# A change to a kernel

A Trainium2 kernel in raw Bass. Each change is traced through the code before it is run; then its result is given, and at the end why.

## The inputs

The reference program's inputs, by name, type and shape:

~~~text
x: float32 [384, 1024]
src: int32 [12288]
dst: int32 [12288]
edge_type_5: int32 [12288]
L0_gnn_edge_type_weights: float32 [4]
L0_gnn_wq: float32 [1024, 1024]
L0_gnn_bq: float32 [1024]
L0_gnn_wk: float32 [1024, 1024]
L0_gnn_bk: float32 [1024]
L0_gnn_wv: float32 [1024, 1024]
L0_gnn_bv: float32 [1024]
L0_gnn_wiq: float32 [1024, 1024]
L0_gnn_biq: float32 [1024]
L0_gnn_wik: float32 [1024, 1024]
L0_gnn_bik: float32 [1024]
L0_gnn_wiv: float32 [1024, 1024]
L0_gnn_biv: float32 [1024]
L0_gnn_wo: float32 [1024, 1024]
L0_gnn_bo: float32 [1024]
L0_mix_wq: float32 [1024, 1024]
L0_mix_wk: float32 [1024, 1024]
L0_mix_wv: float32 [1024, 1024]
L0_mix_wo: float32 [1024, 1024]
L0_mix_bo: float32 [1024]
L0_ffn_expert_sel: float32 [32, 1024]
L0_ffn_keys: float32 [32, 1024, 512]
L0_ffn_values: float32 [32, 512, 1024]
~~~

## The kernel

This version passes the check below. Parts that the changes do not touch are left out, as marked.

~~~python
from contextlib import ExitStack
import concourse.bass as bass
from concourse import mybir
F32 = mybir.dt.float32
FR = mybir.dt.float32r
F16 = mybir.dt.float16
BF = mybir.dt.bfloat16
I32 = mybir.dt.int32
U32 = mybir.dt.uint32
ACT = mybir.ActivationFunctionType
ALU = mybir.AluOpType
AX_X = mybir.AxisListType.X
P = 128
N = 384
NT = N // P
D = 1024
DC = D // P
H = 16
HD = D // H
E = 12288
EC = E // P
LAYERS = EC // 2
GROUPS = [0, 3, 1, 4, 2, 5]
GROUP = 16
FAR_EDGE = 1048576.0
NE = 32
ES = 512
EF = ES // P
TOPK = 4
HALF = 512
# ... lines 31 to 42 left out
EPS_LN = 1e-5
EPS_MIX = 1e-6
RAW = 4
SUB = 4
# ... lines 47 to 51 left out
STEPS = PAIRS * NT
XRING = 19
BLOCK = 4
LEAD = 3
BIAS_PIECES = 4
# ... lines 57 to 63 stand in the diff
COLS = ["bq", "bk", "bv", "biq", "bik"]
CONSTS_AT = [("ident", P), ("after", P), ("ones", P), ("pair", P), ("iota", N), ("layer", EC), ("own", 2 * NT), ("first", NE)]
# ... lines 66 to 72 stand in the diff
    jobs, bank, signalled, sub, at = {}, 0, 0, 0, 0
    for n in names:
        base = n[:-1]
# ... lines 76 to 82 stand in the diff
        bank += banks
        signalled += banks - 1 if subs else banks
        sub += subs
        at += 1
    order = list(jobs)
    for k, n in enumerate(order):
        prev = ([m for m in order[:k] if jobs[m]["set"] == jobs[n]["set"]] or [None])[-1]
        jobs[n]["free"] = jobs[prev]["first"] + jobs[prev]["banks"] if prev else 0
        jobs[n]["bank_free"] = [jobs[prev]["first"] + min(b + 1, jobs[prev]["banks"]) if prev else 0 for b in range(4)]
    jobs["o0"]["set"], jobs["o1"]["set"] = 0, 1
    return jobs, order
def gps_layer_kernel(nc, x, edges, etw, W, cols, rows, selT, keys, values, C, xt_dram, out):
    jobs, order = plan_jobs()
    assert jobs["o1"]["sub_end"] == SUBS
    ctx = ExitStack()
    with ctx:
        def sb(name, shape, dt):
            return ctx.enter_context(nc.sbuf_tensor(name, shape, dt))
        def sem(name):
            return ctx.enter_context(nc.semaphore(name))
# ... lines 103 to 106 left out
        KB = 1024
# ... lines 108 to 111 left out
        WH_AT, WL_AT = RAW_AT + 32 * KB, RAW_AT + 48 * KB
        xnh, xnl = at("xnh", [P, DC, N], FR, A0), at("xnl", [P, DC, N], FR, A0 + 12 * KB)
        mah, mal = at("mah", [P, DC, N], FR, A1), at("mal", [P, DC, N], FR, A1 + 12 * KB)
        mbh, mbl = at("mbh", [P, DC, N], FR, A2), at("mbl", [P, DC, N], FR, A2 + 12 * KB)
        xn = at("xn", [P, NT, D], F32, F0)
        mq = at("mq", [P, DC, N], F32, F0)
        q2h, q2l = at("q2h", [P, DC, N], FR, F0), at("q2l", [P, DC, N], FR, F1)
        mk = at("mk", [P, NT, D], F32, F1)
        kvks = at("kvks", [P, DC, P + 2], F32, F1)
        mv = at("mv", [P, NT, DC, P + 1], F32, F2)
        v2 = at("v2", [P, NT, D], F32, F2)
# ... lines 123 to 129 left out
        key_t = at("key_t", [P, P], F32, A1 + 16 * KB)
# ... lines 131 to 133 left out
        wh = at("wh", [P, SUB, 2, HALF], FR, WH_AT)
        wl = at("wl", [P, SUB, 2, HALF], FR, WL_AT)
# ... lines 136 to 143 left out
        at_place, before = list(range(XRING)), {}
# ... lines 145 to 189 left out
        acc = sb("acc", [P, NT, D], F32)
# ... lines 191 to 194 left out
        call = sb("c_all", [P, sum(w for _, w in CONSTS_AT)], F32)
# ... lines 196 to 203 left out
        ident, after, ones = cst["ident"], cst["after"], cst["ones"]
        col = sb("col", [P, len(COLS), DC], F32)
        sel = sb("sel", [P, DC, NE], F32)
        ei = sb("ei", [P, 3, EC], I32)
        ef = sb("ef", [P, 4, EC], F32)
# ... lines 209 to 214 left out
        w4 = sb("w4", [P, 5, 4], F32)
        stats = sb("stats", [P, NT, 2, 6], F32)
        mv2 = sb("mv2", [P, NT, 4], F32)
        power = sb("power", [P, NT], F32)
# ... lines 219 to 223 left out
        banks = ctx.enter_context(nc.psum_tensor("ps", [P, 8, 512], F32))
        ps = [banks[:, b, :] for b in range(8)]
        x_halves = [banks[:, 2 + v, :].rearrange("p (c t) -> p c t", t=P) for v in range(2)]
        s_x = [sem(f"s_x{t}") for t in range(NT)]
        s_const = sem("s_const")
# ... lines 229 to 232 left out
        s_hi = sem("s_hi")
        s_lo = sem("s_lo")
        s_used = sem("s_used")
        s_bank = sem("s_bank")
        s_free = sem("s_free")
        s_ahi = sem("s_ahi")
        s_dch = sem("s_dch")
        s_ach = sem("s_ach")
        s_pch = sem("s_pch")
        s_seen = sem("s_seen")
        s_bias = sem("s_bias")
        s_xn = sem("s_xn")
        s_xn_a = sem("s_xn_a")
        s_var = sem("s_var")
        s_lo_first = sem("s_lo_first")
        s_root = sem("s_root")
        s_shift = sem("s_shift")
        s_spl = sem("s_spl")
        s_idx = sem("s_idx")
        s_ident = sem("s_ident")
        s_none = sem("s_none")
        s_weight = sem("s_weight")
# ... lines 255 to 257 left out
        s_key = sem("s_key")
# ... lines 259 to 261 left out
        s_keyt = sem("s_keyt")
        s_keyc = sem("s_keyc")
# ... lines 264 to 318 left out
        def nth_split(s):
            return s + 1
        def normed_by_dve(u):
            return u % 3 == 2
        def score_bank(u):
            return u % 4 if u < SLOW_BANKS else u % 6
# ... lines 325 to 330 stand in the diff
            act.wait_ge(s_m, u + 1)
            nc.scalar.activation(sm[:, u % RING, :], sm[:, u % RING, :], ACT.Exp, scale=-1.0, bias=mx[:, 1, u:u + 1],
                                 accum_out=mx[:, 2, u:u + 1]).then_inc(s_e, 1)
        def attention_act(act, split_out):
            def turned_even(hp, k):
# ... lines 336 to 339 left out
                nc.scalar.activation(pT[:, 2 * (hp % 2), :, k // 2 * P:(k // 2 + 1) * P],
                                     ps[turn_bank(u)][:, 0:N].rearrange("p (c n) -> p c n", n=P), ACT.Copy).then_inc(s_pt, 1)
            def pair_hi(hp):
                act.wait_ge(s_pv, hp + 1)
                nc.scalar.activation(mbh[:, hp, :], ps[7][:, 0:N], ACT.Copy).then_inc(s_oh_hi, 1)
# ... lines 345 to 369 left out
        def masked(dve, u):
# ... lines 371 to 373 left out
            nc.vector.tensor_tensor_reduce(out=sm[:, u % RING, :], in0=ps[score_bank(u)][:, 0:N], in1=mask[:, u // 2 % NT, :],
                                           scale=-float(HD) ** -0.5, scalar=3.0e38, op0=ALU.add, op1=ALU.min, accum_out=mx[:, 1, u:u + 1])\
# ... lines 376 to 514 left out
        def bank_filled(eng, j, b):
            if b == j["banks"] - 1 and j["sub_end"] > j["sub"]:
                eng.wait_ge(s_used, j["sub_end"])
            else:
                eng.wait_ge(s_bank, j["signals"] + b + 1)
        def split_early(name):
            k = order.index(name)
            return k + 1 == len(order) or jobs[order[k + 1]]["kind"] is not None
# ... lines 523 to 531 left out
            return 8 * s + 8 if s == 1 or 2 <= s < WHOLE - 1 else 4 if s == 0 else 8 * WHOLE - 4
        put_banks, end_banks = (6, 7, 4, 5, 6, 7), (6, 7, 0, 1, 6, 7)
        share_keys, share_values = [8 * WHOLE - 20 + n for n in (0, 1, 8, 9)], [8 * WHOLE - 8 + n for n in (0, 1, 4, 5)]
        turn_banks, part_banks, logit_banks = [(3, 7), (0, 1), (2, 3)], (4, 7, 4), (5, 7, 7)
# ... lines 536 to 550 stand in the diff
            def expert_chunks(src_ap, first_seat, c):
                e = [sp.value_load(slotx[0:1, q:q + 1], min_val=0, max_val=NE - 1) for q in (first_seat, first_seat + 1)]
                for half in range(2):
                    for side in range(2):
                        n = c + 2 * half + side
                        sp.wait_ge(s_spent, spent(n))
                        sp.dma_start(ring[at_place[n]], src_ap[bass.ds(e[side], 1), half].rearrange("a p k n -> p (a k) n"))\
# ... lines 558 to 560 left out
            for c, chunk in enumerate(ahead):
                if c < 2:
                    sp.wait_ge(s_lo, nth_split(2 * (CHUNKS - RAW + c) + 1))
                elif c == 2:
                    sp.wait_ge(s_t, 2 * STEPS - 10)
                elif c == 3:
                    sp.wait_ge(s_m, 2 * STEPS)
                elif c == 5:
                    sp.wait_ge(s_t, 2 * STEPS - 5)
                elif c == 6:
                    sp.wait_ge(s_t, 2 * STEPS)
                elif c == 7:
                    sp.wait_ge(s_pv, PAIRS)
                elif c in (11, 12):
                    sp.wait_ge(s_lo, nth_split(2 * (CHUNKS - RAW + c - 9) + 1))
                elif c == 17:
                    sp.wait_ge(s_rows01, 1)
                    for t in range(2):
                        sp.wait_ge(s_xtd[t], 16)
                elif c == 18:
                    sp.wait_ge(s_first, 2)
                    sp.wait_ge(s_xtd[2], 16)
                elif c == 13:
                    sp.wait_ge(s_used, SUBS - 2)
                elif c == 15:
                    sp.wait_ge(s_used, SUBS)
                elif c >= XRING:
                    sp.wait_ge(s_spent, spent(c))
                sp.dma_start(ring[at_place[c]], chunk).then_inc(s_ring[at_place[c]], 16)
            sp.wait_ge(s_slots, 1)
# ... lines 591 to 595 left out
            with sp.Fori(0, turns) as i:
                later = (i + 15) >> 4
                e = [sp.value_load(slotx[0:1, bass.ds(4 * i + LATE + q, 1)], min_val=0, max_val=NE - 1) for q in range(6)]
                for src_ap, half0, places, sides in ((keys, 0, share_keys, (2, 3)), (values, 2, share_values, (0, 1)), (values, 2, share_values, (2, 3))):
                    for half in range(2):
                        for q in sides:
# ... lines 602 to 604 left out
                            sp.wait_ge(s_spent, at_first + 4 * i + later * (in_turn - at_first))
                            sp.dma_start(ring[at_place[n]], src_ap[bass.ds(e[q], 1), half].rearrange("a p k n -> p (a k) n"))\
                                .then_inc(s_ring[at_place[n]], 16)
                for half in range(2):
                    for q in range(2):
                        n = share_keys[q] + 2 * half
                        sp.wait_ge(s_spent, 4 * WHOLE + half + 1 + 4 * i)
                        sp.dma_start(ring[at_place[n]], keys[bass.ds(e[4 + q], 1), half].rearrange("a p k n -> p (a k) n"))\
                            .then_inc(s_ring[at_place[n]], 16)
            for half in range(2):
                for q in range(2):
                    n = share_keys[q] + 2 * half
                    sp.wait_ge(s_ring[at_place[n]], ring_landed(n, turns))
            for v in range(2):
                for t in range(NT):
                    sp.wait_ge(s_add, 6 * (WHOLE - 1) + 6 * turns + 3 * v + t + 1)
                    cs = slice(v * HALF, (v + 1) * HALF)
                    sp.dma_start(out[t * P:(t + 1) * P, cs], acc[:, t, cs]).then_inc(s_out, 16)
            sp.wait_ge(s_out, 16 * 2 * NT)
        @block.gpsimd
# ... lines 625 to 630 stand in the diff
            nc.gpsimd.tensor_tensor(ef[:, 3, :], ef[:, 3, :], ef[:, 1, :], ALU.add).then_inc(s_key, 1)
            def rows_of_keys(k):
# ... lines 633 to 643 stand in the diff
            for m in range(2):
                for t in range(NT):
                    pool.dma_start(plane_rows[m][:, t, :], none[:, :]).then_inc(s_init, 16)
# ... lines 647 to 654 stand in the diff
            pool.wait_ge(s_bias, BIAS_PIECES)
            for t in range(NT):
                for cs in pieces:
                    nc.gpsimd.tensor_tensor(acc[:, t, cs], acc[:, t, cs], mbo_b[:, cs], ALU.add).then_inc(s_bias, 1)
            pool.wait_ge(s_init, 16 * 2 * NT)
            pool.wait_ge(s_weight, 1)
            for t in range(NT):
                nc.gpsimd.indirect_dma_start(plane[0], bass.IndirectOffsetOnAxis(diag[:, t:t + 1].bitcast(U32), 0), w4[:, 4, 3:4], None,
# ... lines 663 to 679 left out
            pool.wait_ge(s_free, jobs["mix2"]["first"] + jobs["mix2"]["banks"])
            for m, to in ((0, mask), (1, late)):
                pool.wait_ge(s_edge[m], 16 * (EC // 2))
# ... lines 683 to 697 left out
            pool.wait_ge(s_used, SUBS)
# ... lines 699 to 719 left out
            pool_wait(s_g[0], 16 * (WHOLE // 2))
            pool_wait(s_g[1], 16 * (WHOLE // 2) + 16 * turns)
        @block.scalar
        def _(act):
# ... lines 724 to 734 stand in the diff
                chain[0] += 1
                ins.then_inc(s_ach, 1)
                act.wait_ge(s_ach, chain[0])
            def split(upto):
                for s in range(done[0], min(upto, SUBS)):
                    c = s // 2
                    act.wait_ge(s_load[c % RAW], load_done(c))
                    if s >= SUB:
                        act.wait_ge(s_used, s - SUB + 1)
                    nc.scalar.activation(wh[:, s % SUB], raw[:, c % RAW, 2 * (s % 2):2 * (s % 2) + 2, :], ACT.Copy)\
                        .then_inc(s_hi, 1)
                done[0] = max(done[0], min(upto, SUBS))
            def bank_of(j, b):
                return ps[4 * j["set"] + b]
            colno = {n: k for k, n in enumerate(COLS)}
            bias_of = {"v": "bv", "q": "bq", "k": "bk", "q2": "biq", "k2": "bik"}
# ... lines 751 to 772 stand in the diff
                if name == "o1":
                    for to, what in ((after_h, after), (ones_h, ones), (iota_h, cst["iota"][:, 0:P])):
                        nc.scalar.activation(to, what, ACT.Copy).then_inc(s_half, 1)
                    nc.scalar.activation(rank_of_lane.rearrange("p (h a b) -> p h a b", h=P // SHARE, b=BLOCK),
                                         cst["iota"][:, 0:P].rearrange("p (h b a) -> p h a b", h=P // SHARE, b=BLOCK), ACT.Copy).then_inc(s_half, 1)
# ... lines 778 to 796 stand in the diff
                            act.wait_ge(s_idx, len(GROUPS))
                        o = 4 * oh_ + b
                        nc.scalar.activation(into[base][:, o, :], pb[:, 0:N], ACT.Identity,
                                             bias=col[:, colno[bias_of[base]], o:o + 1]).then_inc(s_ahi, 1)
                    elif base in ("mq", "mk"):
                        width = N if base == "mq" else HALF
                        bank_filled(act, j, b)
                        if len(elu_banks) >= 2:
                            act.wait_ge(s_free, elu_banks[-2] + 1)
                        t = etmp[:, len(elu_banks) % 2, 0:width]
                        link(nc.scalar.activation(t, pb[:, 0:width], ACT.Relu, scale=-1.0))
                        nc.scalar.activation(t, t, ACT.Exp, scale=-1.0).then_inc(s_ahi, 1)
                        elu_banks.append(j["first"] + b)
            def turned_rows(t, half):
                act.wait_ge(s_xtt, 2 * t + half + 1)
                nc.scalar.activation(xtT[:, 4 * half:4 * half + 4, t * P:(t + 1) * P],
                                     ps[turn_banks[t][half]][:, :].rearrange("p (c t) -> p c t", t=P), ACT.Copy).then_inc(s_xtc, 1)
            def parts_out(t):
                act.wait_ge(s_part, t + 1)
                nc.scalar.activation(parts[t][:, :], ps[part_banks[t]][:, 0:P], ACT.Copy).then_inc(s_parted, 1)
            def gate_exp(t):
                act.wait_ge(s_r, t + 1)
                nc.scalar.activation(gates[:, t, :], ps[logit_banks[t]][:, NE * (t % 2):NE * (t % 2) + NE], ACT.Exp, scale=-1.0).then_inc(s_ra, 1)
# ... lines 820 to 831 left out
            for half in range(2):
                act.wait_ge(s_first, half + 1)
                nc.scalar.activation(xgT[0][:, 4 * half:4 * half + 4, :], x_halves[half], ACT.Copy).then_inc(s_xa, 1)
# ... lines 835 to 894 left out
        def _(dve):
            chain = [0]
            def link(ins):
                chain[0] += 1
                ins.then_inc(s_dch, 1)
                dve.wait_ge(s_dch, chain[0])
            done = [0]
            units = [0]
            def same_keys(u):
# ... lines 904 to 906 left out
                for q in range(4 * c, 4 * c + 4):
                    g = GROUP * GROUPS[k] + q
                    link(nc.vector.scalar_tensor_tensor(junk[:, :], key_rows[k % 3][:, q * P:(q + 1) * P], ef[:, 3, g:g + 1],
                                                        after[:, :], ALU.is_equal, ALU.mult, accum_out=dup[:, g:g + 1]))
                if c == 3:
                    gs = slice(GROUP * GROUPS[k], GROUP * GROUPS[k] + GROUP)
                    nc.vector.scalar_tensor_tensor(idx[:, gs], dup[:, gs], FAR_EDGE, ef[:, 3, gs], ALU.mult, ALU.add).then_inc(s_idx, 1)
            def split(upto):
                for s in range(done[0], min(upto, SUBS)):
# ... lines 916 to 923 stand in the diff
            def row_stats(t, k):
                link(nc.vector.bn_stats(stats[:, t, k, :], acc[:, t, k * 512:(k + 1) * 512]))
            def norms(t0, t1, out_tile, done_sem, parts):
                for t in range(t0, t1):
                    link(nc.vector.bn_aggr(mv2[:, t, 0:2], stats[:, t, :, :].rearrange("p a b -> p (a b)")))
                v, y, z = mv2[:, t0:t1, 1], mv2[:, t0:t1, 2], mv2[:, t0:t1, 3]
                link(nc.vector.tensor_scalar(v, v, EPS_LN, -0.5, ALU.add, ALU.mult))
                link(nc.vector.tensor_scalar(y.bitcast(I32), v.bitcast(I32), -0.5, float(MAGIC), ALU.mult, ALU.add))
                for k in range(3):
                    if t1 - t0 == 1:
                        link(nc.vector.scalar_tensor_tensor(z, y, v, y, ALU.mult, ALU.mult))
                    else:
                        link(nc.vector.tensor_tensor(z, y, y, ALU.mult))
                        link(nc.vector.tensor_tensor(z, z, v, ALU.mult))
                    link(nc.vector.scalar_tensor_tensor(y, z, 1.5, y, ALU.add, ALU.mult))
                width = D // parts
                for t in range(t0, t1):
                    for k in range(parts):
# ... lines 942 to 992 stand in the diff
                    nc.vector.tensor_scalar(w4[:, 4, :], w4[:, 4, :], float(HD) ** 0.5, None, ALU.mult).then_inc(s_weight, 1)
                    dve.wait_ge(s_weight, 1)
                    edge_values(link)
                if name == "k21":
                    split(j["sub_end"] + LEAD - 1)
                    for u in range(EARLY):
                        masked(dve, u)
                    for i in range(EARLY // 2):
# ... lines 1001 to 1025 stand in the diff
                        o = 4 * half + b
                        ahi += 1
                        dve.wait_ge(s_ahi, ahi)
                        nc.vector.scalar_tensor_tensor(lo[:, o, :], pb[:, 0:N], col[:, colno[bias_of[base]], o:o + 1],
                                                       hi[:, o, :].bitcast(F32), ALU.add, ALU.subtract).then_inc(s_free, 1)
                    elif base in ("mq", "mk"):
                        width = N if base == "mq" else HALF
# ... lines 1033 to 1035 left out
                        dve.wait_ge(s_ahi, ahi)
                        elus += 1
                        nc.vector.scalar_tensor_tensor(to, pb[:, 0:width], 0.0, t, ALU.max, ALU.add).then_inc(s_free, 1)
                    elif base == "mv":
                        nc.vector.tensor_copy(mv[:, b, 4 * half:4 * half + 4, 0:P], pb[:, :].rearrange("p (c e) -> p c e", e=P)).then_inc(s_free, 1)
                    elif base == "v2":
                        if half == 0 and b == 0:
                            dve.wait_ge(s_rows, 16 * N_ROWS)
                        cs = slice(half * HALF, (half + 1) * HALF)
                        nc.vector.tensor_tensor(v2[:, b, cs], pb[:, :], biv_b[:, cs], ALU.add).then_inc(s_free, 1)
                    elif base in ("mo", "o"):
                        cs = slice(half * HALF, (half + 1) * HALF)
                        nc.vector.tensor_tensor(acc[:, b, cs], pb[:, :], acc[:, b, cs], ALU.add).then_inc(s_free, 1)
                        if name == "o1":
                            dve.wait_ge(s_free, j["first"] + b + 1)
                            row_stats(b, 1)
                            norms(b, b + 1, xt, s_xt, 2 if b == NT - 1 else 1)
                    elif name == "lin":
# ... lines 1054 to 1062 left out
                        last.then_inc(s_free, 1)
# ... lines 1064 to 1200 left out
            rest = [gate_rest[:, k, :].rearrange("p (t k) -> p t k", k=TOPK) for k in range(2)]
            part = [gate_bf[:, :, k].rearrange("p (t k) -> p t k", k=TOPK) for k in range(GATE_PARTS)]
# ... lines 1203 to 1228 left out
            def y_add(s, g, bank):
                dve.wait_ge(s_put, 6 * s + g + 1)
                rows_of = acc[:, g % NT, g // NT * HALF:(g // NT + 1) * HALF]
                nc.vector.tensor_tensor(rows_of, ps[bank], rows_of, ALU.add).then_inc(s_add, 1)
# ... lines 1233 to 1267 left out
        @block.tensor
        def _(pe):
            def mm3(o, ah, al, bh_, bl_, start, stop):
                nc.tensor.matmul(o, ah, bh_, start=start, stop=False)
                nc.tensor.matmul(o, ah, bl_, start=False, stop=False)
# ... lines 1273 to 1285 stand in the diff
                j = jobs["o0"]
                for i in range(i0, i1):
                    s = j["sub"] + i // 2
                    if i == 0:
                        pe.wait_ge(s_free, j["free"])
                        pe.wait_ge(s_m, att_units - 3)
                    pe.wait_ge(s_o, i + 1)
                    pe.wait_ge(s_lo, nth_split(s))
                    for b in range(NT):
                        bs = slice(b * P, (b + 1) * P)
                        last = mm3(ps[4 * j["set"] + b][:, :], mbh[:, i, bs], mbl[:, i, bs], wh[:, s % SUB, i % 2, :], wl[:, s % SUB, i % 2, :],
                                   i == 0, i == DC - 1)
                        if i == DC - 1 and b < NT - 1:
# ... lines 1299 to 1304 stand in the diff
                    pe.wait_ge(s_free, end["lin"])
                else:
                    pe.wait_ge(s_free, end[f"mix{t - 1}"])
                for c in range(DC):
                    to = ps[4 * j["set"] + c // 3]
                    last = nc.tensor.matmul(to[:, (c % 3) * (P + 2):(c % 3 + 1) * (P + 2)], mq[:, c, t * P:(t + 1) * P],
                                            kvks[:, c, :], start=True, stop=True)
                    if c % 3 == 2 or c == DC - 1:
# ... lines 1313 to 1339 stand in the diff
                    continue
                if name in ("mix1", "mix2"):
                    continue
                if name == "o0":
                    continue
                half = int(name[-1]) if name[-1].isdigit() else 0
                base = j["base"]
                bankwise = j["kind"] is not None and not name.startswith("o")
                if j["free"] and not bankwise:
                    pe.wait_ge(s_free, j["free"])
                bk = [ps[4 * j["set"] + b] for b in range(4)]
                if base == "mT":
                    pe.wait_ge(s_free, end["mix2"])
                    for t in range(NT):
                        for b in range(4):
                            o = 4 * half + b
                            last = nc.tensor.transpose(bk[b][:, t * P:(t + 1) * P], mixed[:, t, o * P:(o + 1) * P], ident[:, :])
                            if t == NT - 1:
                                last.then_inc(s_bank, 1)
                elif name == "lin":
                    pe.wait_ge(s_const, 16 * N_CONST)
                    pe.wait_ge(s_free, end["mv0"])
                    for c in range(DC):
                        if c == DC // 2:
                            pe.wait_ge(s_free, end["mv1"])
# ... lines 1365 to 1367 left out
                        if c % 3 == 2 or c == DC - 1:
                            last.then_inc(s_bank, 1)
                elif base == "mix":
                    mix_tile(0)
                elif name == "o1":
                    for b in range(NT):
                        bs = slice(b * P, (b + 1) * P)
                        for q in range(4):
                            s = j["sub"] + q
                            if b == 0:
                                pe.wait_ge(s_lo, nth_split(s))
                            for kb in range(2):
# ... lines 1380 to 1382 left out
                                if i == DC - 1 and b < NT - 1:
                                    last.then_inc(s_bank, 1)
                            if b == NT - 1:
                                last.then_inc(s_used, 1)
                else:
                    xh, xl = src_of[base]
                    for q in range(4):
# ... lines 1390 to 1412 stand in the diff
                                    pe.wait_ge(s_free, j["bank_free"][b])
                                if j["kind"] == "F":
                                    bs = slice(b * P, (b + 1) * P)
                                    last = mm3(bk[b][:, 0:N], wh[:, s % SUB, kb, bs], wl[:, s % SUB, kb, bs],
                                               xh[:, i, :], xl[:, i, :], first, fin)
                                else:
                                    bs = slice(b * P, (b + 1) * P)
                                    last = mm3(bk[b][:, :], xh[:, i, bs], xl[:, i, bs],
                                               wh[:, s % SUB, kb, :], wl[:, s % SUB, kb, :], first, fin)
                                if fin and b < j["banks"] - 1:
                                    last.then_inc(s_bank, 1)
                        last.then_inc(s_used, 1)
# ... lines 1425 to 1441 left out
            pe.wait_ge(s_free, o1_done)
# ... lines 1443 to 1446 left out
            pe.wait_ge(s_free, o1_done + 1)
# ... lines 1448 to 1634 left out
def kernel(**inputs):
# ... lines 1636 to 1650 left out
    gnn, mix, ffn = "L0_gnn_", "L0_mix_", "L0_ffn_"
# ... lines 1652 to 1654 left out
    cols = given("cols", _np.stack([a[gnn + n].reshape(DC, P).T for n in COLS], axis=1))
    rows = {n: given("row_" + n, a[k].reshape(1, D)) for n, k in (("bo", gnn + "bo"), ("mbo", mix + "bo"), ("biv", gnn + "biv"))}
    selT = given("sel", a[ffn + "expert_sel"].reshape(NE, DC, P).transpose(2, 1, 0))
# ... lines 1658 to 1668 left out
    C = {"all": given("c_all", _np.concatenate([_np.asarray(consts[n]).astype(f4) for n, _ in CONSTS_AT], axis=1))}
# ... lines 1670 to 1677 left out
~~~

## The check

Each version is built for the chip and then run in the instruction-level simulator with its race detector on. The run must end, and the outputs must be finite and agree with the reference within bounds. A version can fail by a data race, a semaphore race, a deadlock, NaN or inf, wrong values, a read of memory that it has not written, or a refusal by the build. The simulator fills memory that was never written with NaN and refuses most reads of bytes that still belong to an earlier tile. The race detector takes semaphore waits and drains, with what follows from them, as order. Queue order serves between TensorE's matmuls and transposes, except in the row-tile case below; on another engine it does not order a compute instruction's write after an earlier compute instruction's read, whatever the distance. It also counts as data races, when nothing orders them, two engines on one PSUM bank and 32-partition quadrant, reads included; two matmuls from different row tiles of one tiling mode into one bank and quadrant; and two Pool instructions in which different Q7 cores both read or both write the same 16 partitions, the cores being counted from each operand's start partition. A wait on an engine's compute instruction covers its earlier compute instructions. Most reads of SBUF or PSUM bytes last written under another tensor's name are refused, padding included.

## Change 1, to the kernel above

~~~diff
--- before.py
+++ after.py
@@ -57,7 +57,7 @@
 TABLE_AT = 6
 GATE_PARTS = 3
 MAGIC = 0x5F3759DF - 0x40000000 - 0x400000
-PROJ = [("mq", "F"), ("mk", "T"), ("mv", "T"), ("v", "F"), ("mo", "T"), ("q", "F"), ("v2", "T"),
+PROJ = [("mk", "T"), ("mq", "F"), ("mv", "T"), ("v", "F"), ("mo", "T"), ("q", "F"), ("v2", "T"),
         ("k", "F"), ("q2", "F"), ("k2", "F"), ("o", "T")]
 CHUNKS = 4 * len(PROJ)
 SUBS = 2 * CHUNKS
@@ -66,7 +66,7 @@
 N_CONST = 4
 N_ROWS = 3
 def plan_jobs():
-    names = ["xT0", "xT1", "mq0", "mq1", "mk0", "mk1", "mv0", "mv1", "lin", "v0", "mix0", "mix1", "mix2", "v1", "mT0", "mT1", "mo0", "mo1",
+    names = ["xT0", "xT1", "mk0", "mk1", "mq0", "mq1", "mv0", "mv1", "lin", "v0", "mix0", "mix1", "mix2", "v1", "mT0", "mT1", "mo0", "mo1",
              "q0", "q1", "v20", "v21", "k0", "k1", "q20", "q21", "k20", "k21", "att", "o0", "o1"]
     proj = [n for n, _ in PROJ]
     kind = dict(PROJ)
@@ -76,7 +76,7 @@
         if base in proj:
             banks = 4 if kind[base] == "F" else NT
         else:
-            banks = {"at": 0, "li": 3, "mix": 3}.get(base, 4)
+            banks = 2 if n == "xT1" else {"at": 0, "li": 3, "mix": 3}.get(base, 4)
         subs = 4 if base in proj else 0
         jobs[n] = dict(set=0 if base == "mix" else at % 2, first=bank, signals=signalled, banks=banks, sub=sub, sub_end=sub + subs, kind=kind.get(base), base=base,
                        half=int(n[-1]) if n[-1].isdigit() else 0)
@@ -325,6 +325,8 @@
         def turn_bank(u):
             return (2, 3, 6, 7, 4, 5)[u] if u < 2 * NT else (6, 3, 4, 5, 6, 3)[u % 6]
         elu_banks = []
+        def x_bank(t, k):
+            return 6 - 2 * t + k
         def head_rows(side):
             return slice(HD * side, HD * side + HD)
         def exps(act, u):
@@ -536,15 +538,21 @@
         o1_done = jobs["o1"]["first"] + 1
         @block.sync
         def _(sp):
-            for t in range(NT):
+            for t in range(NT - 1):
                 sp.dma_start(acc[:, t, :], x[t * P:(t + 1) * P, :]).then_inc(s_x[t], 16)
             sp.dma_start(ei[:, :, :], edges).then_inc(s_edges, 16)
-            sp.wait_ge(s_x[NT - 2], 16)
             for c in range(CHUNKS):
                 if c >= RAW:
                     sp.wait_ge(s_lo, 2 * (c - RAW + 1))
                 n = PROJ[c // 4][0]
                 sp.dma_start(raw[:, c % RAW, :, :], W[n][c % 4]).then_inc(s_load[c % RAW], 16)
+                if c == 0:
+                    sp.dma_start(acc[:, NT - 1, :], x[(NT - 1) * P:, :]).then_inc(s_x[NT - 1], 16)
+                if c == 1:
+                    sp.dma_start(w4[:, 0, :], etw.to_broadcast([P, 4])).then_inc(s_const, 16)
+                    sp.dma_start(call[:, P:], C["all"][:, P:]).then_inc(s_const, 16)
+                    sp.dma_start(col[:, :, :], cols).then_inc(s_const, 16)
+                    sp.dma_start(sel[:, :, :], selT).then_inc(s_const, 16)
                 if c == RAW + 1:
                     for to, n in ((bo_b, "bo"), (mbo_b, "mbo"), (biv_b, "biv")):
                         sp.dma_start(to[:, :], rows[n].to_broadcast([P, D])).then_inc(s_rows, 16)
@@ -625,6 +633,11 @@
         def _(pool):
             nc.gpsimd.memset(none[:, :], NEG).then_inc(s_none, 1)
             nc.gpsimd.memset(power[:, :], -0.5).then_inc(s_none, 1)
+            def root_of(t):
+                pool.wait_ge(s_var, t + 1)
+                nc.gpsimd.tensor_tensor(mv2[:, t:t + 1, 2], mv2[:, t:t + 1, 1], power[:, t:t + 1], ALU.pow).then_inc(s_root, 1)
+            pool.wait_ge(s_none, 2)
+            root_of(0)
             pool.wait_ge(s_ef, 1)
             nc.gpsimd.tensor_scalar(ef[:, 3, :], ef[:, 0, :], float(N), None, ALU.mult).then_inc(s_far, 1)
             pool.wait_ge(s_far, 1)
@@ -633,11 +646,10 @@
                 g = GROUP * GROUPS[k]
                 pool.dma_start(key_rows[k % 3][:, :], key_dram[g * P:(g + GROUP) * P, :].rearrange("e o -> o e").to_broadcast([P, GROUP * P]))\
                     .then_inc(s_rowk[k % 3], 16)
-            pool.wait_ge(s_none, 2)
-            pool.wait_ge(s_var, 1)
-            nc.gpsimd.tensor_tensor(mv2[:, :, 2], mv2[:, :, 1], power[:, :], ALU.pow).then_inc(s_root, 1)
+            root_of(1)
             pool.wait_ge(s_keyc, 1)
             pool.dma_start(key_dram.rearrange("(g p) o -> g (p o)", p=P), key_t[0:EC, :]).then_inc(s_keyd, 16)
+            root_of(2)
             pool.wait_ge(s_keyd, 16)
             for k in range(3):
                 rows_of_keys(k)
@@ -647,8 +659,8 @@
             pool.wait_ge(s_idx, 1)
             rows_of_keys(3)
             pool.wait_ge(s_rows, 16 * N_ROWS)
-            pool.wait_ge(s_xn, NT)
-            pool.wait_ge(s_xn_a, 1)
+            pool.wait_ge(s_xn, 2)
+            pool.wait_ge(s_xn_a, 2 * (NT - 1))
             pieces = [slice(k * D // BIAS_PIECES, (k + 1) * D // BIAS_PIECES) for k in range(BIAS_PIECES)]
             for cs in pieces:
                 nc.gpsimd.tensor_tensor(mbo_b[:, cs], mbo_b[:, cs], bo_b[:, cs], ALU.add).then_inc(s_bias, 1)
@@ -724,11 +736,6 @@
             act.dma_start(call[:, 0:P], C["all"][:, 0:P]).then_inc(s_ident, 16)
             act.wait_ge(s_edges, 16)
             nc.scalar.activation(ef[:, 0:3, :], ei[:, :, :], ACT.Copy).then_inc(s_ef, 1)
-            act.wait_ge(s_x[NT - 1], 16)
-            act.dma_start(w4[:, 0, :], etw.to_broadcast([P, 4])).then_inc(s_const, 16)
-            act.dma_start(call[:, P:], C["all"][:, P:]).then_inc(s_const, 16)
-            act.dma_start(col[:, :, :], cols).then_inc(s_const, 16)
-            act.dma_start(sel[:, :, :], selT).then_inc(s_const, 16)
             done = [0]
             chain = [0]
             def link(ins):
@@ -751,22 +758,38 @@
             into = {"v": mah, "q": mbh, "k": mah, "q2": q2h, "k2": mbh}
             ahi = [0]
             act.wait_ge(s_keyt, 1)
-            nc.scalar.activation(key_t[0:EC, :], ps[0][0:EC, 0:P], ACT.Copy).then_inc(s_keyc, 1)
+            nc.scalar.activation(key_t[0:EC, :], ps[5][0:EC, 0:P], ACT.Copy).then_inc(s_keyc, 1)
+            def tile_norm(t):
+                act.wait_ge(s_shift, t)
+                for k in range(2):
+                    cs = slice(k * HALF, (k + 1) * HALF)
+                    nc.scalar.activation(xn[:, t, cs], acc[:, t, cs], ACT.Identity, scale=mv2[:, t, 2:3], bias=mv2[:, t, 3:4]).then_inc(s_xn_a, 1)
+            def tile_hi(t):
+                for k in range(2):
+                    act.wait_ge(s_bank, 2 * t + k + 1)
+                    nc.scalar.activation(xnh[:, 4 * k:4 * k + 4, t * P:(t + 1) * P],
+                                         ps[x_bank(t, k)].rearrange("p (c n) -> p c n", n=P), ACT.Copy).then_inc(s_ahi, 1)
             split(1)
-            act.wait_ge(s_shift, 1)
-            nc.scalar.activation(xn[:, NT - 1, 0:HALF], acc[:, NT - 1, 0:HALF], ACT.Identity, scale=mv2[:, NT - 1, 2:3],
-                                 bias=mv2[:, NT - 1, 3:4]).then_inc(s_xn_a, 1)
+            tile_hi(0)
+            split(2)
+            tile_norm(1)
+            split(3)
+            tile_hi(1)
+            split(4)
+            tile_norm(2)
+            tile_hi(2)
             for name in order:
                 j = jobs[name]
+                if name.startswith("xT"):
+                    continue
                 if name == "att":
                     attention_act(act, lambda: split(jobs["o0"]["sub_end"]))
                     continue
-                if name == "mq1":
+                if name == "mk1":
                     act.wait_ge(s_spl, 1)
                     link(nc.scalar.activation(w4[:, 2, :], w4[:, 1, :], ACT.Exp, scale=-1.0))
                     nc.scalar.activation(w4[:, 3, :], w4[:, 2, :], ACT.Ln, bias=1.0).then_inc(s_ra, 1)
-                if not name.startswith("xT"):
-                    split(j["sub_end"] + LEAD + (1 if name == "mix2" else 0))
+                split(j["sub_end"] + LEAD + (1 if name == "mix2" else 0))
                 if name == "k21":
                     for u in range(EARLY):
                         exps(act, u)
@@ -778,19 +801,17 @@
                 oh_ = int(name[-1]) if name[-1].isdigit() else 0
                 for b in range(j["banks"]):
                     pb = bank_of(j, b)
-                    if b == 1 and split_early(name) and not name.startswith("xT"):
+                    if b == 1 and split_early(name):
                         split(j["sub_end"] + LEAD + 1)
                     if name == "k21" and b == 3:
                         exps(act, EARLY)
-                    if name == "xT1" and b in (0, 2):
-                        split(3 + b // 2)
                     base = j["base"]
-                    if base in ("xT", "mT"):
+                    if base == "mT":
                         bank_filled(act, j, b)
                         if name == "mT0" and b == 0:
                             act.wait_ge(s_bias, BIAS_PIECES * (NT + 1))
                             act.wait_ge(s_init, 16 * 3 * NT)
-                        nc.scalar.activation((xnh if base == "xT" else mbh)[:, 4 * oh_ + b, :], pb[:, 0:N], ACT.Copy).then_inc(s_ahi, 1)
+                        nc.scalar.activation(mbh[:, 4 * oh_ + b, :], pb[:, 0:N], ACT.Copy).then_inc(s_ahi, 1)
                     elif base in into:
                         bank_filled(act, j, b)
                         if name == "v0" and b == 0:
@@ -916,8 +937,8 @@
                     dve.wait_ge(s_hi, nth_split(s))
                     nc.vector.tensor_tensor(wl[:, s % SUB], raw[:, (s // 2) % RAW, 2 * (s % 2):2 * (s % 2) + 2, :],
                                             wh[:, s % SUB].bitcast(F32), ALU.subtract).then_inc(s_lo, 1)
-                    if s >= jobs["mq1"]["sub_end"]:
-                        for u in range(units[0], min(units[0] + (2 if s == jobs["mk0"]["sub_end"] else 1), 4 * len(GROUPS))):
+                    if s >= jobs["mk1"]["sub_end"]:
+                        for u in range(units[0], min(units[0] + (2 if s == jobs["mq0"]["sub_end"] else 1), 4 * len(GROUPS))):
                             same_keys(u)
                             units[0] += 1
                 done[0] = max(done[0], min(upto, SUBS))
@@ -942,51 +963,73 @@
                         cs = slice(k * width, (k + 1) * width)
                         nc.vector.tensor_scalar(out_tile[:, t, cs], acc[:, t, cs], mv2[:, t, 0:1], mv2[:, t, 2:3],
                                                 ALU.subtract, ALU.mult).then_inc(done_sem, 1)
-            for t in range(NT):
+            def variance(t):
                 dve.wait_ge(s_x[t], 16)
                 for k in range(2):
                     row_stats(t, k)
-            for t in range(NT):
                 link(nc.vector.bn_aggr(mv2[:, t, 0:2], stats[:, t, :, :].rearrange("p a b -> p (a b)")))
-            mean, var, root, rest = [mv2[:, :, k] for k in range(4)]
-            nc.vector.tensor_scalar(var, var, EPS_LN, None, ALU.add).then_inc(s_var, 1)
-            dve.wait_ge(s_root, 1)
-            link(nc.vector.scalar_tensor_tensor(rest, root, -0.5, root, ALU.mult, ALU.mult))
-            link(nc.vector.tensor_tensor(rest, rest, var, ALU.mult))
-            link(nc.vector.scalar_tensor_tensor(root, rest, 1.5, root, ALU.add, ALU.mult))
-            nc.vector.scalar_tensor_tensor(rest, mean, -1.0, root, ALU.mult, ALU.mult).then_inc(s_shift, 1)
-            for t in range(NT - 1):
-                nc.vector.tensor_scalar(xn[:, t, :], acc[:, t, :], mv2[:, t, 0:1], mv2[:, t, 2:3], ALU.subtract, ALU.mult).then_inc(s_xn, 1)
-            nc.vector.tensor_scalar(xn[:, NT - 1, HALF:], acc[:, NT - 1, HALF:], mv2[:, NT - 1, 0:1], mv2[:, NT - 1, 2:3],
-                                    ALU.subtract, ALU.mult).then_inc(s_xn, 1)
+                nc.vector.tensor_scalar(mv2[:, t:t + 1, 1], mv2[:, t:t + 1, 1], EPS_LN, None, ALU.add).then_inc(s_var, 1)
+            def newton(t):
+                mean, var, root, rest = [mv2[:, t:t + 1, k] for k in range(4)]
+                dve.wait_ge(s_root, t + 1)
+                link(nc.vector.scalar_tensor_tensor(rest, root, -0.5, root, ALU.mult, ALU.mult))
+                link(nc.vector.tensor_tensor(rest, rest, var, ALU.mult))
+                link(nc.vector.scalar_tensor_tensor(root, rest, 1.5, root, ALU.add, ALU.mult))
+                if t >= 1:
+                    nc.vector.scalar_tensor_tensor(rest, mean, -1.0, root, ALU.mult, ALU.mult).then_inc(s_shift, 1)
+            def tile_lo(t, k):
+                dve.wait_ge(s_ahi, 2 * t + k + 1)
+                part = xnh[:, 4 * k:4 * k + 4, t * P:(t + 1) * P]
+                nc.vector.tensor_tensor(xnl[:, 4 * k:4 * k + 4, t * P:(t + 1) * P], ps[x_bank(t, k)].rearrange("p (c n) -> p c n", n=P),
+                                        part.bitcast(F32), ALU.subtract).then_inc(s_free, 1)
             def first_lo(kb, done_sem):
                 dve.wait_ge(s_hi, nth_split(0))
                 nc.vector.tensor_tensor(wl[:, 0, kb], raw[:, 0, kb, :], wh[:, 0, kb].bitcast(F32), ALU.subtract).then_inc(done_sem, 1)
+            variance(0)
+            variance(1)
+            newton(0)
+            for k in range(2):
+                cs = slice(k * HALF, (k + 1) * HALF)
+                nc.vector.tensor_scalar(xn[:, 0, cs], acc[:, 0, cs], mv2[:, 0, 0:1], mv2[:, 0, 2:3], ALU.subtract, ALU.mult).then_inc(s_xn, 1)
             first_lo(0, s_lo_first)
+            tile_lo(0, 0)
+            first_lo(1, s_lo)
             done[0] = 1
+            newton(1)
+            split(2)
+            tile_lo(0, 1)
+            variance(2)
+            tile_lo(1, 0)
+            tile_lo(1, 1)
+            split(3)
+            newton(2)
+            split(4)
+            tile_lo(2, 0)
+            tile_lo(2, 1)
             colno = {n: k for k, n in enumerate(COLS)}
             bias_of = {"v": "bv", "q": "bq", "k": "bk", "q2": "biq", "k2": "bik"}
             parts = {"v": (mah, mal), "q": (mbh, mbl), "k": (mah, mal), "q2": (q2h, q2l), "k2": (mbh, mbl)}
-            ahi = 0
+            ahi = 2 * NT
             elus = 0
             for name in order:
                 j = jobs[name]
+                if name.startswith("xT"):
+                    continue
                 if name == "att":
                     attention_dve(dve, lambda: split(jobs["o0"]["sub_end"]))
                     continue
                 half = int(name[-1]) if name[-1].isdigit() else 0
                 base = j["base"]
-                if name == "mq0":
-                    split(4)
+                if name == "mk0":
                     dve.wait_ge(s_key, 1)
                     link(nc.vector.tensor_scalar(ei[:, 2, :], ef[:, 2, :], 3.0, None, ALU.add))
                     link(nc.vector.tensor_single_scalar(ei[:, 2, :], ei[:, 2, :], 3, ALU.bitwise_and))
                     link(nc.vector.tensor_copy(ef[:, 2, :], ei[:, 2, :]))
                     link(nc.vector.memset(mv[:, :, :, P], 1.0))
-                if name == "mq1":
+                if name == "mk1":
                     dve.wait_ge(s_const, 16 * N_CONST)
                     nc.vector.scalar_tensor_tensor(w4[:, 1, :], w4[:, 0, :], -1.0, w4[:, 0, :], ALU.mult, ALU.max).then_inc(s_spl, 1)
-                if name == "mk0":
+                if name == "mq0":
                     dve.wait_ge(s_ra, 1)
                     link(nc.vector.tensor_scalar(diag[:, :], cst["own"][:, 0:NT], float(N + 1), None, ALU.mult))
                     link(nc.vector.scalar_tensor_tensor(w4[:, 4, :], w4[:, 0, :], 0.0, w4[:, 3, :], ALU.max, ALU.add))
@@ -1001,25 +1044,20 @@
                         inverse(dve, i)
                     split(j["sub_end"] + LEAD)
                     normed(dve, 2)
-                elif not name.startswith("xT"):
+                else:
                     split(j["sub_end"] + LEAD + (1 if name == "mix2" else 0))
                 for b in range(j["banks"]):
-                    if name == "xT1" and b in (0, 2):
-                        split(2 + b // 2)
-                    if name == "xT0" and b == 1:
-                        first_lo(1, s_lo)
-                    if b == 1 and split_early(name) and not name.startswith("xT"):
+                    if b == 1 and split_early(name):
                         split(j["sub_end"] + LEAD + 1)
                     pb = ps[4 * j["set"] + b]
                     if name == "k21" and b in (0, 2):
                         masked(dve, EARLY + b // 2)
                     if name != "lin":
                         bank_filled(dve, j, b)
-                    if base in ("xT", "mT"):
-                        hi, lo = (xnh, xnl) if base == "xT" else (mbh, mbl)
+                    if base == "mT":
                         ahi += 1
                         dve.wait_ge(s_ahi, ahi)
-                        nc.vector.tensor_tensor(lo[:, 4 * half + b, :], pb[:, 0:N], hi[:, 4 * half + b, :].bitcast(F32),
+                        nc.vector.tensor_tensor(mbl[:, 4 * half + b, :], pb[:, 0:N], mbh[:, 4 * half + b, :].bitcast(F32),
                                                 ALU.subtract).then_inc(s_free, 1)
                     elif base in parts:
                         hi, lo = parts[base]
@@ -1273,13 +1311,13 @@
                 return nc.tensor.matmul(o, al, bh_, start=False, stop=stop)
             def keep_turning(count):
                 for _ in range(count):
-                    nc.tensor.transpose(ps[7][:, 0:P], ident, ident)
+                    nc.tensor.transpose(ps[1][:, 0:P], ident, ident)
             def keep_warm(count):
                 for _ in range(count):
                     nc.tensor.matmul(ps[0][:, :], ones_h, after_h[:, None, :].to_broadcast([P, 4, P]), start=True, stop=True)
             src_of = {"mq": (xnh, xnl), "mk": (xnh, xnl), "mv": (xnh, xnl), "v": (xnh, xnl), "q": (xnh, xnl), "k": (xnh, xnl),
                       "mo": (mbh, mbl), "v2": (mah, mal), "q2": (mbh, mbl), "k2": (mah, mal), "o": (mbh, mbl)}
-            needs = {"mo": "mT", "v2": "v", "q2": "q", "k2": "k", "mq": "xT"}
+            needs = {"mo": "mT", "v2": "v", "q2": "q", "k2": "k"}
             end = {n: jobs[n]["first"] + jobs[n]["banks"] for n in order}
             pe.wait_ge(s_ident, 16)
             def out_part(i0, i1):
@@ -1299,6 +1337,74 @@
                             last.then_inc(s_bank, 1)
                     if i % 2 == 1:
                         last.then_inc(s_used, 1)
+            def first_projection():
+                def turn_x(t, k):
+                    for c in range(4):
+                        last = nc.tensor.transpose(ps[x_bank(t, k)][:, c * P:(c + 1) * P], xn[:, t, (4 * k + c) * P:(4 * k + c + 1) * P], ident)
+                    last.then_inc(s_bank, 1)
+                def hi_hi(t, q):
+                    for kb in range(2):
+                        nc.tensor.matmul(ps[t][:, :], xnh[:, 2 * q + kb, t * P:(t + 1) * P], wh[:, q, kb, :], start=(q + kb == 0), stop=False)
+                def hi_lo(t, q):
+                    for kb in range(2):
+                        if t == 0:
+                            if q == 0 and kb == 0:
+                                pe.wait_ge(s_lo_first, 1)
+                            else:
+                                pe.wait_ge(s_lo, nth_split(q))
+                        nc.tensor.matmul(ps[t][:, :], xnh[:, 2 * q + kb, t * P:(t + 1) * P], wl[:, q, kb, :], start=False, stop=False)
+                def lo_hi(t, q):
+                    for kb in range(2):
+                        last = nc.tensor.matmul(ps[t][:, :], xnl[:, 2 * q + kb, t * P:(t + 1) * P], wh[:, q, kb, :], start=False, stop=(q == 3 and kb == 1))
+                    if t == NT - 1:
+                        last.then_inc(s_used, 1)
+                    elif q == 3:
+                        last.then_inc(s_bank, 1)
+                def three(t, q):
+                    hi_hi(t, q)
+                    hi_lo(t, q)
+                    lo_hi(t, q)
+                keep_turning(16)
+                pe.wait_ge(s_key, 1)
+                nc.tensor.transpose(ps[5][0:EC, 0:P], ef[:, 3, :], ident).then_inc(s_keyt, 1)
+                for k in range(2):
+                    pe.wait_ge(s_xn, k + 1)
+                    turn_x(0, k)
+                keep_turning(4)
+                pe.wait_ge(s_hi, nth_split(0))
+                pe.wait_ge(s_ahi, 1)
+                hi_hi(0, 0)
+                hi_lo(0, 0)
+                pe.wait_ge(s_free, 1)
+                lo_hi(0, 0)
+                pe.wait_ge(s_hi, nth_split(1))
+                hi_hi(0, 1)
+                lo_hi(0, 1)
+                hi_lo(0, 1)
+                pe.wait_ge(s_xn_a, 1)
+                turn_x(1, 0)
+                pe.wait_ge(s_keyc, 1)
+                pe.wait_ge(s_xn_a, 2)
+                turn_x(1, 1)
+                pe.wait_ge(s_hi, nth_split(2))
+                pe.wait_ge(s_free, 2)
+                hi_hi(0, 2)
+                lo_hi(0, 2)
+                pe.wait_ge(s_free, 3)
+                three(1, 0)
+                three(1, 1)
+                hi_lo(0, 2)
+                pe.wait_ge(s_free, 4)
+                three(1, 2)
+                pe.wait_ge(s_hi, nth_split(3))
+                three(0, 3)
+                for k in range(2):
+                    pe.wait_ge(s_xn_a, 3 + k)
+                    turn_x(2, k)
+                three(1, 3)
+                for q in range(4):
+                    pe.wait_ge(s_free, 5 + q // 2)
+                    three(2, q)
             def mix_tile(t):
                 j = jobs[f"mix{t}"]
                 if t == 0:
@@ -1313,27 +1419,10 @@
                         last.then_inc(s_bank, 1)
             for name in order:
                 j = jobs[name]
-                if name == "xT1":
+                if name in ("xT0", "xT1"):
                     continue
-                if name == "xT0":
-                    keep_turning(24)
-                    pe.wait_ge(s_key, 1)
-                    nc.tensor.transpose(ps[0][0:EC, 0:P], ef[:, 3, :], ident).then_inc(s_keyt, 1)
-                    keep_turning(16)
-                    pe.wait_ge(s_keyc, 1)
-                    def turn_x(t, o):
-                        return nc.tensor.transpose(ps[o][:, t * P:(t + 1) * P], xn[:, t, o * P:(o + 1) * P], ident)
-                    pe.wait_ge(s_xn, 1)
-                    for o in range(DC):
-                        turn_x(0, o)
-                    pe.wait_ge(s_xn, 2)
-                    for o in range(DC):
-                        turn_x(1, o)
-                        if o == 0:
-                            pe.wait_ge(s_xn_a, 1)
-                        elif o == DC // 2:
-                            pe.wait_ge(s_xn, NT)
-                        turn_x(2, o).then_inc(s_bank, 1)
+                if name == "mk0":
+                    first_projection()
                     continue
                 if name == "att":
                     attention_pe(pe, out_part)
@@ -1390,23 +1479,15 @@
                         s = j["sub"] + q
                         if name == "v1" and q in (1, 2):
                             mix_tile(q)
-                        if name == "mq0" and q == 0:
-                            pe.wait_ge(s_free, 1)
-                        elif base in needs and half == 0:
+                        if base in needs and half == 0:
                             made_by = jobs[needs[base] + str(q // 2)]
                             pe.wait_ge(s_free, made_by["first"] + 2 * (q % 2) + 2)
                         if name == "k21" and q == 3:
                             for i in range(EARLY // 2):
                                 scores(pe, i)
-                        if name == "mq0" and q == 0:
-                            pe.wait_ge(s_lo_first, 1)
-                        else:
-                            pe.wait_ge(s_lo, nth_split(s))
+                        pe.wait_ge(s_lo, nth_split(s))
                         for kb in range(2):
                             i = 2 * q + kb
-                            if name == "mq0" and i == 1:
-                                pe.wait_ge(s_lo, nth_split(s))
-                                pe.wait_ge(s_free, 2)
                             first, fin = q == 0 and kb == 0, q == 3 and kb == 1
                             for b in range(j["banks"]):
                                 if first and bankwise and j["free"]:
~~~

### Trace

**1. Hunks in order.**
- `PROJ` and `names`: mk goes before mq. This changes weight order and job order.
- `xT1` has 2 banks instead of 4, which shifts `first` and `signals`.
- `x_bank(t, k)` = `6 - 2 * t + k`: PSUM banks 6,7 / 4,5 / 2,3.
- sync: x tile 2 loads after weight chunk 0; the four constant DMAs move here after chunk 1.
- Pool: `root_of(t)`, one power per tile (`s_var`, `s_root`, `mv2`); new waits on `s_xn` and `s_xn_a`.
- scalar: constant DMAs gone; key copy from bank 5; `tile_norm`, `tile_hi`; xT jobs skipped.
- vector: `variance`, `newton`, `tile_lo`; xT jobs skipped; `same_keys` hooks renamed.
- tensor: `keep_turning` on bank 1; `first_projection` does transposes and mk0, using `s_bank`, `s_free`, `s_used`; mq0 special cases gone.

**2. Job table.** xT0: set 0, first 0, signals 0, banks 4. xT1: set 1, first 4, signals 4, banks 2. mk0: set 0, first 6, signals 6, banks 3, subs 0 to 4. It adds 2 to `signalled`, so mk1 has signals 8, first 9. Does the new code make these totals? `turn_x` runs six times, giving 6 on `s_bank`. `lo_hi` at q = 3 for t = 0 and t = 1 gives 2 more, total 8. `tile_lo` gives 6 on `s_free`. `lo_hi` at t = 2 gives 4 on `s_used`. Totals agree; their order is checked in step 7.

**3. DMA moves.** `s_x[2]` gets its 16 from the new DMA after chunk 0. `variance(2)` waits for it. `s_const` still gets 4 × 16, matching `N_CONST` = 4. Closed.

**4. Per-tile statistics.** `variance(t)` links each `bn_stats` and `bn_aggr`, then increments `s_var` on the in-place add. `root_of(t)` waits `s_var` ≥ t + 1 and both memsets through `s_none` 2. `newton(t)` waits `s_root` ≥ t + 1, and links three operations before reading root. For t = 1 and 2 `s_shift` becomes 1 and 2, and `tile_norm(t)` waits for exactly t. Pool operands are SBUF. Does tile 1's write disturb tile 0's root? The columns differ: `mv2[:, t:t + 1, ...]`. The Pool's later wait `s_xn_a` ≥ 4 follows `s_shift` 2, which covers the statistics reads of `acc`. Closed.

**5. Can the engines block each other?** Vector: variance 0 and 1, newton 0 (Pool root 0 needs only `s_var` 1 and its memsets), xn tile 0, then `first_lo(0)`, which needs scalar `split(1)`. Scalar first waits `s_keyt`, which needs `s_key`, which needs `s_ef`, issued earlier on scalar. PE then waits `s_xn` 1, 2 and makes `s_bank` 1, 2; `tile_hi(0)` gives `s_ahi` 1, 2; `tile_lo(0,0)` gives `s_free` 1. `hi_lo(0, 0)` needs `s_lo_first` and `s_lo` 1. `hi_lo(0, 1)` needs `s_lo` 2, from vector `split(2)` after `newton(1)`; Pool's `root_of(1)` needs `s_var` 2. `turn_x(1, k)` needs `s_xn_a` 1, 2, from `tile_norm(1)` after `s_shift` 1. `tile_hi(1)` then waits `s_bank` 3, 4. `tile_lo(1, *)` makes `s_free` 3, 4. `hi_lo(0, 2)` needs `s_lo` 3, from `split(3)`. `three(0, 3)` needs `s_hi` 4 and `s_lo` 4; the latter follows `newton(2)`, whose Pool step needs `s_keyc` and `s_var` 3. No cycle appears.

**6. Banks for tiles 0 and 1, and operands.** Key output in bank 5 is read by scalar; `turn_x(1, 1)` writes bank 5 after `pe.wait_ge(s_keyc, 1)`. `hi_hi(0, 1)` reads `xnh` chunks 2, 3, in the first half made by `s_ahi` 1. `hi_hi(0, 2)` reads chunks 4, 5 after `s_free` 2. `three(1, 0)` follows `s_free` 3, and `three(1, 2)` follows `s_free` 4. Bank 1 is touched only by PE until mk0's result. Bank 2 begins accumulating in `three(2, 0)` after `s_free` 5. Those close, provided the tile 2 turns themselves are handed over correctly.

**7. Which increment makes `s_bank` 5?** `tile_hi(2)` runs `act.wait_ge(s_bank, 2 * t + k + 1)`: 5 for k = 0 and 6 for k = 1. That assumes the six turns are the first six increments. The PE program order is:
- `turn_x(0, 0)`, `turn_x(0, 1)`: 1, 2.
- `turn_x(1, 0)`, `turn_x(1, 1)`: 3, 4.
- `three(0, 3)`: its `lo_hi(0, 3)` takes `elif q == 3: last.then_inc(s_bank, 1)`: 5.
- `turn_x(2, 0)`: 6. `turn_x(2, 1)`: 7.
- `three(1, 3)`: 8.

So `three(0, 3)` stands before the tile 2 turns and takes the fifth count. Scalar's wait for 5 is met when mk0's bank 0 is finished, before the four transposes of `turn_x(2, 0)` into bank 2. The wait for 6 is met by `turn_x(2, 0)`, before `turn_x(2, 1)` fills bank 3.

**8. Does anything else order the scalar read after the turn?** Before `tile_hi(2)` scalar runs `tile_norm(2)`, which only waits `s_shift` 2 and increments `s_xn_a` to 3 and 4. PE waits on those, which orders PE after the norm, not scalar's later PSUM read after PE. `tile_hi(2)` has no other wait. Its k = 0 read of `ps[2]` is therefore unordered with `turn_x(2, 0)` writing `ps[2]`; likewise k = 1 with bank 3.

Scalar and PE both start on bank 2 as soon as `three(0, 3)` ends, if the norms are already done. The Trainium skill's PSUM page states that a TensorE write and a ScalarE read of one bank and quadrant at once raise a collision and that the hardware does not arbitrate. If scalar reads first, bank 2 has had no earlier writer in the printed code, so unwritten bytes could be read too; the missing order exists on every schedule.

**9. Remaining places.** mk0's consumers wait `s_bank` 7 and 8 and `s_used` 4. Count 7 comes from `turn_x(2, 1)`, after `three(0, 3)` on PE, so bank 0 is covered; 8 covers bank 1. mk1 in set 1 waits 5, 6, 6 on `s_free`, later than the reads of banks 4, 5 and 6 (counts 3, 4, 1). mq0's bank 3 comes after `s_free` 6. mq writes `F0` over `xn` long after the turns. These close.

**10. Weighing.** One fault stands: `s_bank` counts 5 and 6 no longer mean tile 2's turns. It is an unordered scalar read against TensorE writes in PSUM banks 2 and 3, certain for the race detector and early in the kernel. NaN or unwritten bytes are the alternative symptom. The forecast is a data race.

Verdict before the run: it fails with a data race (chance of passing: 4 in 100).

### Result

The version failed with a data race.

~~~text
PsumBankConflict: PSUM bank conflict (core 0): Activation READ(ps) and the earlier PE WRITE(ps) both use PSUM bank 2, partitions 0-31, and nothing orders them: the earlier instruction is PE instruction #83 and engine Activation is only synchronized with PE instructions through #79.
Prior Instruction I-4642 :  PE Matmult out=[dt.float32@ps_set+1408:[[4096, 128], [1, 128]]] in=[dt.float32@c_all_set:[[1030, 128], [1, 128]], dt.float32@xn_55_set+2432:[[3072, 128], [1, 128]]] start_tensor_calc=True stop_tensor_calc=True is_transpose=True tile_size=(128, 128) tile_position=(0, 0)  update:S[s_bank]++1
Current Instruction I-2175 : ACT Activation wait:S[s_bank]>=5 out=[dt.float32r@xnh_49_set+256:[[3072, 128], [384, 4], [1, 128]]] in=[dt.float32@ps_set+1024:[[4096, 128], [1, 512]], 0, 1, 0] func=ActivationFunctionType.Copy  update:S[s_ahi]++1
~~~

## Trying a fix

Step 7 found this. PE instruction #83, updating `s_bank`, is the last transpose of `turn_x(2, 0)` into bank 2; Activation's wait `s_bank>=5` reaches only #79, the end of `three(0, 3)`. The turns must take counts 5 and 6; moving them first also keeps the job table's numbering.

~~~diff
--- before.py
+++ after.py
@@ -1397,9 +1397,9 @@
                 pe.wait_ge(s_free, 4)
                 three(1, 2)
-                pe.wait_ge(s_hi, nth_split(3))
-                three(0, 3)
                 for k in range(2):
                     pe.wait_ge(s_xn_a, 3 + k)
                     turn_x(2, k)
+                pe.wait_ge(s_hi, nth_split(3))
+                three(0, 3)
                 three(1, 3)
                 for q in range(4):
~~~

Tile 2's turns now make `s_bank` 5 and 6, and `three(0, 3)` and `three(1, 3)` make 7 and 8, as `tile_hi(2)` and mk0's readers expect. The risk is a deadlock: the turns need `s_xn_a` 3 and 4, thus `newton(2)`, which needs `s_free`-independent work, `s_lo` 3 and Pool's root, none of it from `three(0, 3)`. Totals stay equal. A fault in left-out lines remains possible, but a pass is likely. Chance of passing: 85 in 100.

The patched version passed the check.

The pass confirms step 7's count and the reordering as its cure; the patched version was not run on a chip. It gives up one freedom of the change's order: `three(0, 3)` now stands behind PE's waits for tile 2's norms. The try's "must take counts 5 and 6" is too strong: waits for 6 and 7 would also name these turns. Nor does `newton(2)` need "`s_lo` 3": it waits for `s_root`, and `split(3)` merely precedes it on vector.

## Why change 1 failed

Where the compute instructions of one engine make all the increments of a counting semaphore, as PE's do here on `s_bank`, a wait for a count orders the waiting engine after the instruction that makes that count in program order and those before it, not after later ones. The rule for the bank is the check's: two engines on one PSUM bank and quadrant need an order between them. Before the change, every x transpose was issued before the first projection matmul, so no projection increment could take a transpose's count. The Trainium skill's PSUM page says the hardware raises a collision and does not arbitrate, so a chip is exposed too, by collision or by reading before the transposes land (not run).

The trace in hindsight. The forecast was right. Steps 7 and 8 decided it and hold: the first counts `s_bank` in PE order, the second finds no other wait in `tile_hi(2)`. The failing run confirms the bank 2 half; the bank 3 half is the same arithmetic and was not reported, and the NaN alternative of step 8 was not shown. The deadlock walk of step 5 was made for the failing order, and the pass shows that the patched version's new order does not block either. In the patched version the waits for 5 and 6 name the tile 2 turns, which closes both halves.

To carry over. When instructions of one engine that increment one counting semaphore are put in a new order, list the increments in that engine's program order and check which instruction each waited count now names; matching totals are not enough.
